# A change to a kernel

A Trainium2 kernel in raw Bass. Each change is traced through the code before it is run; then its result is given, and at the end why.

## The inputs

From the reference program:

~~~python
kernel_name = 'mk_macaron_d1_jaxref_r4_9f8d67'
~~~

The reference program's inputs, by name, type and shape:

~~~text
L0_attn_x: float32 [1, 4096, 256]
L0_attn_Wq: float32 [256, 256]
L0_attn_bq: float32 [256]
L0_attn_Wk: float32 [256, 256]
L0_attn_bk: float32 [256]
L0_attn_Wv: float32 [256, 256]
L0_attn_bv: float32 [256]
L0_attn_Wo: float32 [256, 256]
L0_attn_bo: float32 [256]
L0_ffn_router_weight: float32 [256, 8]
L0_ffn_gate_up_proj: float32 [8, 256, 512]
L0_ffn_gate_up_proj_bias: float32 [8, 512]
L0_ffn_down_proj: float32 [8, 256, 256]
L0_ffn_down_proj_bias: float32 [8, 256]
~~~

## The kernel

This version passes the check below. Parts that the changes do not touch are left out, as marked.

~~~python
from contextlib import ExitStack
import concourse.bass as bass
from concourse import mybir
ALU = mybir.AluOpType
ACT = mybir.ActivationFunctionType
AX = mybir.AxisListType
F32 = mybir.dt.float32
F32R = mybir.dt.float32r
BF16 = mybir.dt.bfloat16
I32 = mybir.dt.int32
U32 = mybir.dt.uint32
P = 128
T, H = 4096, 256
NT = T // P
NG = NT // 2
KC = H // P
E, I = 8, 256
# ... lines 18 to 22 left out
NS = T * TOPK // P + E
NP = NS // 2
FULL = T * TOPK // P + E - 1
RING = 4
QC = 8
QK = QC // 2
NQC = NQ // QC
PAD = 16
LIMIT, ALPHA = 7.0, 1.702
EPS = 1e-5
GLU_LIMIT = 6.9999536
MASKED = -3.0e38
SKIP = 16384.0
# ... lines 36 to 41 stand in the diff
C_P = C_SIN + NT * ROT
C_EPS = C_P + 2
C_E = C_EPS + 1
NCONST = C_E + E
NB = H
Q32, Q64 = 32, 64
# ... lines 48 to 53 stand in the diff
def repeat(eng, count, body):
    body(0)
    with eng.Fori(1, count) as it:
        body(it)
def stages(eng, step):
    for g in range(4):
        step(g, g, 0)
    with eng.Fori(1, NG // 4 - 1) as it:
        for j in range(4):
            step(it * 4 + j, j, it)
    for g in range(NG - 4, NG):
        step(g, g % 4, g // 4)
class Steps:
    def __init__(self, eng, sem, passed):
        self.eng, self.sem, self.passed, self.n, self.done_in_body = eng, sem, passed, 0, 0
    def hold(self):
        self.eng.sem_inc(self.passed, 1)
    def mark(self, ins):
        self.n = self.n + 1
        self.done_in_body += 1
        ins.then_inc(self.sem, 1)
        return self.n
    def need(self, n):
        self.eng.wait_ge(self.sem, n)
    def done(self, ins):
        self.need(self.mark(ins))
# ... lines 80 to 99 left out
def build(nc, x, Wq, bq, Wk, bk, Wv, bv, Wo, bo, Wr, Wup, bup, Wdn, bdn, consts, out):
# ... lines 101 to 103 left out
    def sem(name):
        return ctx.enter_context(nc.semaphore(name))
    def scratch(name, shape, dt=F32):
        return nc.dram_tensor(name, shape, dt).ap()
    with ctx:
# ... lines 109 to 121 left out
        xT = [sb(f"xT_{h}", [P, 2, 2, KC, P], F32R) for h in ("hi", "lo")]
# ... lines 123 to 133 left out
        slot_gate = sb("slot_gate", [P, RING, 2], F32)
# ... lines 135 to 141 left out
        work = sb("work", [P, WORK], F32)
        ps = ctx.enter_context(nc.psum_tensor("ps", [P, 8, 512], F32))
        ident = cst[:, C_ID:C_ID + P]
        def area(at, *shape, dt=F32):
# ... lines 146 to 148 left out
            words = n // 2 if dt is BF16 else n
            assert at + words <= WORK
            v = work[:, at:at + words]
            if dt is not F32:
# ... lines 153 to 170 left out
        xg = area(0, RING, 2, H + 1)
# ... lines 172 to 174 left out
        ysb = area(4616, RING, 2, H)
# ... lines 176 to 194 left out
        bstage = area(2304, NB)
        x_loaded = [sem(f"x_loaded{c}") for c in range(4)]
        consts_loaded = sem("consts_loaded")
        router_loaded = sem("router_loaded")
        out_w_loaded = sem("out_w_loaded")
        raw_loaded = [sem(f"raw_loaded{e}") for e in range(RAW)]
        xn_odd = sem("xn_odd")
        logits_made, logit_T_made, logits_turned_made = sem("logits_made"), sem("logit_T_made"), sem("logits_turned_made")
        raw_hi = sem("raw_hi")
        raw_lo = sem("raw_lo")
        folded = sem("folded")
        up_hi = sem("up_hi")
        qk_loaded, qk_folded, qk_hi, qk_lo = sem("qk_loaded"), sem("qk_folded"), sem("qk_hi"), sem("qk_lo")
# ... lines 208 to 214 stand in the diff
        pool_step = sem("pool_step")
        pool_passed = sem("pool_passed")
        dve_passed = sem("dve_passed")
        class Norm:
            def __init__(self, n):
                s = self.s = lambda name: sem(f"{name}{n}")
                self.var, self.sd, self.norm_in, self.xn = s("var"), s("sd"), s("norm_in"), s("xn")
                self.x_T, self.x_hi, self.x_lo = s("x_T"), s("x_hi"), s("x_lo")
        class Layer(Norm):
            def __init__(self, n):
                super().__init__(n)
                s = self.s
                self.xn_stored = [s(f"xn_stored_{j}") for j in range(2 if n else 4)]
# ... lines 228 to 232 left out
                self.hot_used, self.routed = s("hot_used"), s("routed")
                self.ones_in = s("ones_in")
                self.gathered = [s(f"gathered_{k}") for k in range(RING)]
                self.scattered = [s(f"scattered_{k}") for k in range(RING)]
                self.gu, self.glu, self.act = s("gu"), s("glu"), s("act")
                self.a_T, self.a_hi, self.a_lo = s("a_T"), s("a_hi"), s("a_lo")
                self.y_ps, self.y_sb = s("y_ps"), s("y_sb")
                self.y_loaded = [s(f"y_loaded_{j}") for j in range(4 if n else 2)]
                self.y_used = s("y_used")
        L = [Layer(0), Layer(1)]
        A = Norm(2)
        qk_ps, qk_sb, rot_parts, rot_done = sem("qk_ps"), sem("qk_sb"), sem("rot_parts"), sem("rot_done")
        rot_cos, g_used = sem("rot_cos"), sem("g_used")
        q_stored = [sem("q_stored_a"), sem("q_stored_b")]
        q_loaded = [sem(f"q_loaded_{j}") for j in range(4)]
        mid_pe, mid_dve, m_hi, m_lo = sem("mid_pe"), sem("mid_dve"), sem("m_hi"), sem("m_lo")
        q_T, q_hi, q_lo, o_ps, x_done = sem("q_T"), sem("q_hi"), sem("q_lo"), sem("o_ps"), sem("x_done")
        out_stored = sem("out_stored")
        block = ctx.enter_context(nc.Block())
        x_v = x.rearrange("b (p i) h -> p (b i) h", p=P)
        out_v = out.rearrange("b (p i) h -> p (b i) h", p=P)
        xn_v = [d.rearrange("(p i) h -> p i h", p=P) for d in xn_dram]
# ... lines 255 to 260 stand in the diff
                    area(w, 2, QK, NS * 2, dt=BF16).rearrange("p v k (j r) -> p v k j r", r=2))
        @block.sync
        def _(sp):
            sp.dma_start(cst[:, :], consts).then_inc(consts_loaded, 16)
            def load_x(c):
                sp.dma_start(xs[:, 8 * c:8 * c + 8, :], x_v[:, 8 * c:8 * c + 8, :]).then_inc(x_loaded[c], 16)
            sp.dma_start(up_bias[:, :], bup).then_inc(consts_loaded, 16)
            for c in range(4):
                load_x(c)
            def load_raw(e):
                if e >= RAW:
                    sp.wait_ge(raw_lo, e - RAW + 1)
# ... lines 273 to 279 stand in the diff
                             Wdn[e].rearrange("(c p) f -> p c f", p=P)).then_inc(loaded, 16)
            sp.wait_ge(bias_in, 1)
            sp.wait_ge(iotas_made, 1)
            def load_folded(dst, w, w_bias, loaded):
                sp.dma_start(dst[:, 1, :], w[P:2 * P, :]).then_inc(loaded, 16)
                sp.dma_start(dst[1:P, 0, :], w[1:P, :]).then_inc(loaded, 16)
                sp.dma_start(dst[0:1, 0, :], w_bias.rearrange("(a o) -> a o", a=1)).then_inc(loaded, 16)
            def store_xn(g):
                sp.wait_ge(L[0].xn, g + 1)
                sp.wait_ge(xn_odd, g + 1)
                sp.dma_start(pair(xn_v[0], g)[:, :, 0:H - 1], xn_f[g % 4][:, :, 1:H]).then_inc(L[0].xn_stored[g % 4], 16)
            stored = 0
            for e in range(E):
                while stored < STORES_AHEAD[e]:
                    store_xn(stored)
                    stored += 1
# ... lines 296 to 302 stand in the diff
            sp.dma_start(first_row[:, 1, 0:H], Wv[0:1, :].to_broadcast([P, H])).then_inc(qk_loaded, 16)
            def wait_scattered(n):
                for k in range(RING):
                    sp.wait_ge(L[n].scattered[k], 16 * sum(halves(s) for s in range(k, NP, RING)))
            wait_scattered(0)
            for b in range(2):
                sp.dma_start(ybuf[:, b], pair(y_v[0], b)).then_inc(L[0].y_loaded[b], 16)
            sp.wait_ge(qk_lo, 1)
            load_folded(wv, Wv, bv, out_w_loaded)
            sp.dma_start(wo, Wo.rearrange("(c p) o -> p c o", p=P)).then_inc(out_w_loaded, 16)
            with sp.Fori(0, NG // 2 - 1) as it:
                for b in range(2):
                    g = it * 2 + b
                    sp.wait_ge(L[0].y_used, g + 1)
                    sp.dma_start(ybuf[:, b], pair(y_v[0], g + 2)).then_inc(L[0].y_loaded[b], 16)
            for b in range(2):
                sp.wait_ge(q_stored[b], 16 * (NG // 2))
            sp.wait_ge(g_used, NG)
            for j in range(4):
                sp.dma_start(qin[:, j], pair(q_dram, j)).then_inc(q_loaded[j], 16)
            with sp.Fori(0, NG // 4 - 1) as it:
                for j in range(4):
                    g = it * 4 + j
                    sp.wait_ge(q_T, g + 1)
                    sp.dma_start(qin[:, j], pair(q_dram, g + 4)).then_inc(q_loaded[j], 16)
            wait_scattered(1)
            for j in range(4):
                sp.dma_start(ybuf[:, j], pair(y_v[1], j)).then_inc(L[1].y_loaded[j], 16)
            def finish(g, j, more):
                sp.wait_ge(L[1].y_used, g + 1)
                if more:
                    sp.dma_start(ybuf[:, j], pair(y_v[1], g + 4)).then_inc(L[1].y_loaded[j], 16)
                sp.dma_start(pair(out_v, g), pair(xs, g)).then_inc(out_stored, 16)
            with sp.Fori(0, NG // 4 - 1) as it:
                for j in range(4):
                    finish(it * 4 + j, j, True)
            for j in range(4):
                finish(NG - 4 + j, j, False)
            sp.wait_ge(out_stored, 16 * NG)
        @block.gpsimd
        def _(pool):
            st = Steps(pool, pool_step, pool_passed)
            st.done(nc.gpsimd.memset(wr[:, :, :], 0.0))
            pool.dma_start(wr[:, :, P - E:P], Wr.rearrange("(c p) e -> p c e", p=P)).then_inc(router_loaded, 16)
            numbers_v = numbers[:, :].rearrange("p (n k) -> p n k", k=2)
            def make_iotas():
                for k, (dst, n, pattern, base) in enumerate((
                        (iotaS, P, [[1, P], [0, 2]], 0),
                        (iotaJ, NS, [[1, NS], [0, 2]], 0),
# ... lines 352 to 358 stand in the diff
                for a in range(KC):
                    for f in range(0, dst.shape[-1], H):
                        ins = nc.gpsimd.tensor_tensor(dst[:, a, f:f + H], src[:, a, f:f + H],
                                                      hi[:, a, f:f + H].bitcast(F32), ALU.subtract)
                return ins
            for e in range(E):
                pool.wait_ge(up_hi, KC * (e + 1))
                low(up_w[1][:, :, e, :], raws[e % RAW][:, 0:KC * F].rearrange("p (c f) -> p c f", c=KC), up_w[0][:, :, e, :])
                pool.wait_ge(raw_hi, e + 1)
                low(dn_w[1][:, :, e, :], raws[e % RAW][:, KC * F:KC * (F + H)].rearrange("p (c f) -> p c f", c=KC),
                    dn_w[0][:, :, e, :]).then_inc(raw_lo, 1)
            def experts(n):
                l = L[n]
                for stored in l.xn_stored:
                    pool.wait_ge(stored, 16 * (NG // len(l.xn_stored)))
                pool.wait_ge(l.gates_stored, 16)
                pool.wait_ge(l.hot_used, NQC)
                nc.gpsimd.memset(xg[:, :, :, 0:1], 1.0).then_inc(l.ones_in, 1)
                pool.wait_ge(l.routed, 1)
                def gather(s):
                    k = s % RING
# ... lines 380 to 390 stand in the diff
                                                oob_is_err=False).then_inc(l.scattered[k], 16)
                for s in range(RING):
# ... lines 393 to 399 stand in the diff
                for s in range(NP - 2, NP):
                    scatter(s)
            experts(0)
            pool.wait_ge(qk_hi, 1)
            low(qk_w[1], qk_raw, qk_w[0]).then_inc(qk_lo, 1)
            def first_pass(g, j, it):
                if isinstance(g, int) and g >= NG - 2:
                    return
                v = qk[:, j % 2].rearrange("p u (h j c) -> p u h j c", j=HD // 2, c=2)
                pool.wait_ge(rot_cos, g + 1)
                pool.wait_ge(rot_parts, g + 1)
                r, i = v[:, :, :, 0:ROT, 0], v[:, :, :, 0:ROT, 1]
                nc.gpsimd.tensor_tensor(r, r, rotr, ALU.subtract)
# ... lines 413 to 421 left out
        def _(act):
            def high_up(e, c):
                act.wait_ge(folded, e + 1)
                nc.scalar.activation(up_w[0][:, c, e, :], raws[e % RAW][:, c * F:(c + 1) * F], ACT.Copy).then_inc(up_hi, 1)
            def high_down(e):
                nc.scalar.activation(dn_w[0][:, :, e, :],
                                     raws[e % RAW][:, KC * F:KC * (F + H)].rearrange("p (c f) -> p c f", c=KC),
                                     ACT.Copy).then_inc(raw_hi, 1)
# ... lines 430 to 451 left out
            def span_normalise(g):
# ... lines 453 to 455 left out
                wait(act, L[0].xn_stored[g % 4], 16 * (g // 4))
# ... lines 457 to 459 left out
            def xn_out(l, n, g, b):
                act.wait_ge(l.xn_T, g + 1)
                if n == 1:
                    act.dma_start(pair(xn_v[n], g)[:, :, 0:H - 1], xn_r[:, b, :, 1:H]).then_inc(l.xn_stored[b], 16)
                wait(act, logits_made, n * NG + g - 1)
                nc.scalar.activation(xTf[:, b], ps[:, b, :].rearrange("p (c u t) -> p c u t", u=2, c=KC),
                                     ACT.Copy).then_inc(l.xn_Tsb, 1)
            def logits_out(n):
                act.wait_ge(logits_made, n * NG + NG)
                nc.scalar.activation(logit_T, ps[:, 6, 0:2 * P].rearrange("p (u t) -> p u t", u=2),
                                     ACT.Copy).then_inc(logit_T_made, 1)
            def norm_step(l, n, g, b):
                if n == 1 and not (isinstance(g, int) and g == NG - 1):
                    sqrt_var(l, 1 - b, g + 1)
# ... lines 474 to 480 stand in the diff
            span_normalise(1)
            for g in range(NG):
                if g % 4 == 1 and g + 3 < NG:
                    span_sqrt(g // 4 + 1)
                if g + 2 < NG:
                    span_normalise(g + 2)
                norm_step(L[0], 0, g, g % 2)
                if g in WEIGHTS_AT:
                    high_parts(WEIGHTS_AT[g])
            logits_out(0)
            high_parts(6)
            def gates(n):
# ... lines 493 to 495 left out
                act.wait_ge(l.gated, 1)
                act.dma_start(xn_v[n][:, :, H - 1:H], first_gate[:, :, None],
                              allow_slow_non_contiguous=True).then_inc(l.gates_stored, 16)
                if n == 0:
                    high_parts(7)
                for ch in range(NQC):
                    act.wait_ge(l.hot_tile, ch + 1)
                    if ch >= 2:
                        act.wait_ge(l.hot_used, ch - 1)
                    _, ht, values = hot(ch % 2)
                    nc.scalar.activation(values[:, 1], ht, ACT.Copy, scale=cst[:, C_P:C_P + 1]).then_inc(l.hot_hi, 1)
                    if ch == 1:
# ... lines 508 to 515 stand in the diff
                def a_hi(s, b):
                    act.wait_ge(l.a_T, s + 1)
                    wait(act, l.y_ps, s - 1)
                    n = halves(s)
                    nc.scalar.activation(aTb[b][0][:, 0:n],
                                         ps[:, 6, :].rearrange("p (u c t) -> p u c t", u=2, c=KC)[:, 0:n], ACT.Copy).then_inc(l.a_hi, 1)
                def half_glu(s, b, u):
                    if u == 0:
                        wait(act, l.act, s - 1)
                    act.wait_ge(l.gu, s * 2 + u + 1)
                    nc.scalar.activation(glu[:, b, u, :],
                                         ps[:, 2 + 2 * b + u, :].rearrange("p (f c) -> p f c", c=2)[:, :, 0],
                                         ACT.Gelu_apprx_sigmoid).then_inc(l.glu, 1)
# ... lines 529 to 539 stand in the diff
                        x_hi(s + 1, 1 - b)
                    half_glu(s, b, 0)
                    if halves(s) == 2:
                        half_glu(s, b, 1)
# ... lines 544 to 550 stand in the diff
                def body(it):
                    for d in range(RING):
                        step(it * RING + 1 + d, d, it)
                body(0)
# ... lines 555 to 565 stand in the diff
            nc.scalar.activation(qk_w[0][:, :, :], qk_raw, ACT.Copy).then_inc(qk_hi, 1)
            def xT_high(g, b):
                act.wait_ge(A.x_T, g + 1)
                nc.scalar.activation(xT[0][:, b], ps[:, b, :].rearrange("p (u c t) -> p u c t", u=2, c=KC),
                                     ACT.Copy).then_inc(A.x_hi, 1)
            def qk_out(g, b, k):
                wait(act, q_stored[b], 16 * k)
                wait(act, g_used, g - 1)
                for u in range(2):
                    act.wait_ge(qk_ps, g * 2 + u + 1)
                    ins = nc.scalar.activation(qk[:, b, u, :], ps[:, 2 + 2 * b + u, :], ACT.Copy)
                ins.then_inc(qk_sb, 1)
            def scale_cos(g, b):
                act.wait_ge(qk_sb, g + 1)
                for u in range(2):
                    w = qk[:, b, u, :].rearrange("p (h j c) -> p h j c", j=HD // 2, c=2)
                    ins = nc.scalar.activation(w[:, :, 0, :], w[:, :, 0, :], ACT.Copy,
# ... lines 583 to 587 left out
            def first_pass(g, j, it):
                b, static = j % 2, isinstance(g, int)
                if not (static and g >= NG):
                    wait(act, g_used, g - 3)
# ... lines 592 to 606 left out
            def q_high(g, b):
                act.wait_ge(q_T, g + 1)
                nc.scalar.activation(xT[0][:, b], ps[:, 2 + b, :].rearrange("p (u c t) -> p u c t", u=2, c=KC),
                                     ACT.Copy).then_inc(q_hi, 1)
# ... lines 611 to 613 left out
            nc.scalar.activation(qk_w[0][:, :, 0:H], ps[:, 4, :].rearrange("p (a o) -> p a o", a=KC),
                                 ACT.Copy).then_inc(m_hi, 1)
            q_high(2, 0)
            sqrt_var(L[1], 0, 0)
            def second_pass(g, j, it):
                b = j % 2
                static = isinstance(g, int)
# ... lines 621 to 628 left out
        def _(pe):
            def transpose4(bank, src, n=2):
                for u in range(n):
                    for c in range(KC):
                        k = (u * KC + c) * P
                        ins = nc.tensor.transpose(ps[:, bank, k:k + P], src[:, u, c * P:(c + 1) * P], ident)
# ... lines 635 to 645 left out
            def xn_transpose(l, g):
                pe.wait_ge(l.xn, g + 1)
                src = xn_r[:, g % 2] if l is L[1] else xn_f[g % 4]
                for u in range(2):
                    if l is L[0] and u == 1:
                        pe.wait_ge(xn_odd, g + 1)
                    for c in range(KC):
                        k = (c * 2 + u) * P
                        ins = nc.tensor.transpose(ps[:, g % 2, k:k + P], src[:, u, c * P:(c + 1) * P], ident)
# ... lines 655 to 664 left out
            def logits_turned(n):
                pe.wait_ge(logit_T_made, n + 1)
                by_tile = ps[:, 4, 0:NT * E].rearrange("p (g u e) -> p u g e", u=2, e=E)
                for u in range(2):
                    ins = nc.tensor.transpose(by_tile[:, u], logit_T[:, u, :], ident)
# ... lines 670 to 677 left out
            def route(l):
# ... lines 679 to 684 left out
                for c in range(NQC):
# ... lines 686 to 694 left out
                    if c == 0:
                        pe.wait_ge(l.name_col, 1)
                        nc.tensor.matmul(ps[0:1, 5, 0:P], name_col[:, 0:1], ident, start=True,
                                         stop=True).then_inc(l.names_T, 1)
            def keep_running(count):
                for _ in range(count):
                    nc.tensor.transpose(ps[:, 4, 0:P], ident, ident)
            names = [[pe.alloc_register(f"expert_{k}{u}") for u in range(2)] for k in range(RING)]
            def experts(l):
                keep_running(50)
                pe.wait_ge(l.routed, 1)
                pe.wait_ge(raw_lo, E)
                pe.wait_ge(raw_hi, E)
                pe.wait_ge(l.ones_in, 1)
                def load_names(s, k):
                    pe.load(names[k], expert[0:1, bass.ds(s * 2, 2)])
# ... lines 711 to 721 stand in the diff
                                      up_w[1][:, c, bass.ds(e, 1), :], c == KC - 1, start=c == 0)
                    ins.then_inc(l.gu, 1)
                def a_transpose(s, b):
                    pe.wait_ge(l.act, s + 1)
                    wait(pe, l.a_lo, s)
# ... lines 727 to 735 stand in the diff
                                          dn_w[0][:, c, bass.ds(e[u], 1), :], dn_w[1][:, c, bass.ds(e[u], 1), :],
                                          c == KC - 1)
                    ins.then_inc(l.y_ps, 1)
                def step(s, d, it):
                    b, last = (1 + d) % 2, isinstance(s, int) and s + 1 >= NP
                    if not last:
                        x_transpose(s + 1, 1 - b, (d + 2) % RING, it + (d + 2) // RING)
                    e = named((d + 1) % RING)
                    up(s, b, 0, e[0])
                    if not last:
                        load_names(s + 1, (d + 2) % RING)
                    if halves(s) == 2:
                        up(s, b, 1, e[1])
                    a_transpose(s - 1, 1 - b)
                    if not (isinstance(s, int) and s < 2):
# ... lines 751 to 758 stand in the diff
                up(0, 0, 1, e[1])
                pe.wait_ge(bias_split, 1)
                def body(it):
# ... lines 762 to 772 stand in the diff
            def a_in(g, j):
                pe.wait_ge(A.xn, g + 1)
                transpose4(j % 2, xn_a[:, j]).then_inc(A.x_T, 1)
            def project(g, b):
                for u in range(2):
                    o = ps[:, 2 + 2 * b + u, :]
                    if u == 0:
                        pe.wait_ge(A.x_lo, g + 1)
                    for c in range(KC):
                        ins = product(o, xT[0][:, b, u, c, :], xT[1][:, b, u, c, :], qk_w[0][:, c, :], qk_w[1][:, c, :],
                                      c == KC - 1, start=c == 0)
                    ins.then_inc(qk_ps, 1)
            def key_sums(g, j, first=False, last=False):
# ... lines 786 to 792 left out
            def first_pass(g, j, it):
                static = isinstance(g, int)
# ... lines 795 to 798 left out
                if static and g == 0:
                    keep_running(12)
                if not (static and g < 3):
                    key_sums(g - 3, (j + 1) % 4, first=static and g == 3, last=static and g == NG + 2)
            keep_running(80)
# ... lines 804 to 824 left out
            def attend(g, b):
                for u in range(2):
                    o = ps[:, 4 + b, u * H:(u + 1) * H]
                    if u == 0:
                        wait(pe, x_done, g - 1)
# ... lines 830 to 832 left out
                    for a in range(KC):
                        ins = product(o, xT[0][:, b, u, a, :], xT[1][:, b, u, a, :], qk_w[0][:, a, 0:H],
# ... lines 835 to 841 left out
            def second_pass(g, j, it):
                b, static = j % 2, isinstance(g, int)
# ... lines 844 to 857 left out
        def _(dve):
# ... lines 859 to 865 left out
            def make_select():
                st.done(v.tensor_tensor(rows, ident[:, 0:E + 1], ident[:, Q32:Q32 + E + 1], ALU.add))
                st.done(v.tensor_tensor(rows, rows, ident[:, Q64:Q64 + E + 1], ALU.add))
                st.done(v.tensor_copy(select[:, :, :], rows[:, :, None].to_broadcast([P, E + 1, P])))
                st.done(v.tensor_scalar(not_first, cst[:, C_P:C_P + 1], 1.0, -1.0, ALU.min, ALU.mult))
            def split_biases():
                dve.wait_ge(bias_loaded, 16 * 6)
                st.done(v.tensor_copy(biases[:, :], bstage))
                st.done(v.tensor_tensor(bstage, bstage, biases[:, :], ALU.subtract))
                for q in (Q32, Q64):
                    st.done(v.tensor_copy(biases[q:q + 32, :], bstage[q:q + 32]))
                st.done(v.tensor_tensor(bstage[Q64:Q64 + 32], bstage[Q64:Q64 + 32], biases[Q64:Q64 + 32, :], ALU.subtract))
                v.tensor_copy(biases[Q64:Q64 + 32, :], bstage[Q64:Q64 + 32]).then_inc(bias_split, 1)
            def shift_up_bias():
# ... lines 880 to 886 stand in the diff
                v.tensor_tensor(w[:, 1, :], w[:, 1, :], row, ALU.subtract)
                return v.scalar_tensor_tensor(out=w[:, 0, :], in0=row, scalar=not_first, in1=w[:, 0, :],
                                              op0=ALU.mult, op1=ALU.add)
            mv = [[sbmv[:, 4 * b + 2 * u:4 * b + 2 * u + 2] for u in range(2)] for b in range(2)]
            def moment(b, c):
                return sbmv[:, 4 * b:4 * b + 4].rearrange("p (u c) -> p u c", c=2)[:, :, c]
            def moments(l, g, b):
                st.hold()
                for u in range(2):
                    ins = v.bn_stats(bst[:, b, u, :], xs[:, bass.ds(g * 2 + u, 1), :].rearrange("p a h -> p (a h)"))
                st.done(ins)
                st.hold()
                for u in range(2):
                    ins = v.bn_aggr(mv[b][u], bst[:, b, u, :])
                ins.then_inc(l.var, 1)
            def inverse(l, g, b):
                dve.wait_ge(l.sd, g + 1)
                return st.mark(v.reciprocal(small[:, 12 + 2 * b:14 + 2 * b], small[:, 8 + 2 * b:10 + 2 * b]))
            def normalise(l, dst, g, b, inverted):
                st.need(inverted)
                for u in range(2):
                    ins = v.tensor_scalar(dst[:, u, 0:H], xs[:, bass.ds(g * 2 + u, 1), :].rearrange("p a h -> p (a h)"),
                                          mv[b][u][:, 0:1], small[:, 12 + 2 * b + u:13 + 2 * b + u],
                                          ALU.subtract, ALU.mult)
                ins.then_inc(l.xn, 1)
            def scale_and_shift(l, g, b):
                wait(dve, l.xn, g - 1)
# ... lines 914 to 963 left out
            def span_normalise(g):
                c, t = g // 4, 2 * (g % 4) + 1
                dve.wait_ge(L[0].norm_in, c + 1)
                wait(dve, L[0].xn_T, g - 3)
                wait(dve, L[0].xn_stored[g % 4], 16 * (g // 4))
# ... lines 969 to 1003 left out
            def route(n):
# ... lines 1005 to 1018 left out
                v.tensor_tensor(small[:, 16:16 + NT], top[:, 1, :], top[:, 0, :], ALU.subtract).then_inc(l.gap, 1)
# ... lines 1020 to 1060 left out
                st.done(v.scalar_tensor_tensor(out=nam[:, 1, :], in0=ps[:, 3, NS:2 * NS], scalar=float(NQ // 2),
                                               in1=nam[:, 1, :], op0=ALU.mult, op1=ALU.add))
                st.done(v.tensor_scalar(nam[:, 0, :], nam[:, 1, :], 0.0, SKIP, ALU.is_equal, ALU.mult))
                v.scalar_tensor_tensor(out=sidx[:, :], in0=nam[:, 1, :], scalar=-1.0, in1=nam[:, 0, :],
                                       op0=ALU.add, op1=ALU.add)
                st.done(v.tensor_scalar(gidx[:, :], nam[:, 1, :], -1.0, 0.0, ALU.add, ALU.max))
                st.done(v.tensor_single_scalar(gidx[:, :], gidx[:, :], 1, ALU.logical_shift_right))
                dve.wait_ge(l.names, 1)
                v.engine_nop().then_inc(l.routed, 1)
                st.done(v.tensor_single_scalar(parity[:, :], sidx[:, :], 1, ALU.bitwise_and))
                st.done(v.tensor_copy(second[:, :], parity[:, :]))
                st.done(v.tensor_scalar(sign[:, :], second[:, :], -1.0, 0.5, ALU.mult, ALU.add))
                st.done(v.tensor_scalar(second[:, :], second[:, :], 0.5, None, ALU.mult))
# ... lines 1074 to 1086 stand in the diff
                def a_lo(s, b):
                    dve.wait_ge(l.a_hi, s + 1)
                    n = halves(s)
                    v.tensor_tensor(aTb[b][1][:, 0:n],
                                    ps[:, 6, :].rearrange("p (u c t) -> p u c t", u=2, c=KC)[:, 0:n],
                                    aTb[b][0][:, 0:n].bitcast(F32), ALU.subtract).then_inc(l.a_lo, 1)
                def clip(s, b, u):
                    if u == 0:
                        wait(dve, l.act, s)
                    dve.wait_ge(l.glu, s * 2 + u + 1)
                    return v.tensor_scalar(upv[:, u, :],
                                           ps[:, 2 + 2 * b + u, :].rearrange("p (f c) -> p f c", c=2)[:, :, 1],
                                           1.0 - LIMIT, 1.0 + LIMIT, ALU.max, ALU.min)
                def activate(s, b, between=None):
                    n = halves(s)
                    ins = clip(s, b, 0)
                    if between is not None:
                        between()
                    if n == 2:
                        ins = clip(s, b, 1)
# ... lines 1107 to 1113 stand in the diff
                    if not (isinstance(s, int) and s + 1 >= NP):
                        x_lo(s + 1, 1 - b, (d + 2) % RING)
                    activate(s, b)
                    a_lo(s - 1, 1 - b)
                def body(it):
                    for d in range(RING):
                        step(it * RING + 1 + d, d)
                st.loop((NP - 1) // RING, RING, body)
# ... lines 1122 to 1129 stand in the diff
                def add(c):
                    return v.tensor_tensor(pair(xs, g), pair(xs, g), ybuf[:, j, :, c, :], ALU.add)
                first = st.mark(add(0))
                if between is not None:
                    between()
                st.need(first)
                add(1).then_inc(l.y_used, 1)
            route(0)
            experts(L[0])
            def xT_low(g, b):
                dve.wait_ge(A.x_hi, g + 1)
                v.tensor_tensor(xT[1][:, b], ps[:, b, :].rearrange("p (u c t) -> p u c t", u=2, c=KC),
                                xT[0][:, b].bitcast(F32), ALU.subtract).then_inc(A.x_lo, 1)
            def rotate(g, b):
                dve.wait_ge(qk_sb, g + 1)
                wait(dve, rot_done, g)
# ... lines 1146 to 1150 left out
            def rotate_whole(g, b):
# ... lines 1152 to 1161 left out
                v.tensor_tensor(r, r, rotr, ALU.subtract)
                v.tensor_tensor(i, i, roti, ALU.add).then_inc(rot_done, 1)
            def first_pass(g, j, it):
                b, static = j % 2, isinstance(g, int)
# ... lines 1166 to 1186 left out
            def q_low(g, b):
                dve.wait_ge(q_hi, g + 1)
                v.tensor_tensor(xT[1][:, b], ps[:, 2 + b, :].rearrange("p (u c t) -> p u c t", u=2, c=KC),
                                xT[0][:, b].bitcast(F32), ALU.subtract).then_inc(q_lo, 1)
# ... lines 1191 to 1198 left out
            v.tensor_tensor(qk_w[1][:, :, 0:H], ps[:, 4, :].rearrange("p (a o) -> p a o", a=KC),
                            qk_w[0][:, :, 0:H].bitcast(F32), ALU.subtract).then_inc(m_lo, 1)
# ... lines 1201 to 1207 left out
            def second_pass(g, j, it):
                b, static = j % 2, isinstance(g, int)
# ... lines 1210 to 1213 left out
                wait(dve, l1.xn_stored[b], 16 * k)
# ... lines 1215 to 1264 left out
~~~

## The check

Each version is built for the chip and then run in the instruction-level simulator with its race detector on. The run must end, and the outputs must be finite and agree with the reference within bounds. A version can fail by a data race, a semaphore race, a deadlock, NaN or inf, wrong values, a read of memory that it has not written, or a refusal by the build. The simulator fills memory that was never written with NaN and refuses most reads of bytes that still belong to an earlier tile. The race detector takes semaphore waits and drains, with what follows from them, as order. Queue order serves between TensorE's matmuls and transposes, except in the row-tile case below; on another engine it does not order a compute instruction's write after an earlier compute instruction's read, whatever the distance. It also counts as data races, when nothing orders them, two engines on one PSUM bank and 32-partition quadrant, reads included; two matmuls from different row tiles of one tiling mode into one bank and quadrant; and two Pool instructions in which different Q7 cores both read or both write the same 16 partitions, the cores being counted from each operand's start partition. A wait on an engine's compute instruction covers its earlier compute instructions. Most reads of SBUF or PSUM bytes last written under another tensor's name are refused, padding included.

## Change 1, to the kernel above

~~~diff
--- before.py
+++ after.py
@@ -36,6 +36,7 @@
 WEIGHTS_AT = {3: 0, 6: 1, 9: 2, 11: 3, 13: 4, 15: 5}
 STORES_AHEAD = {0: 0, 1: 1, 2: 3, 3: 6, 4: 8, 5: 10, 6: 12, 7: 15}
 RAW = 3
+SPLIT = 16
 C_ID, C_UP, C_BLK = 0, P, 2 * P
 C_COS = 3 * P
 C_SIN = C_COS + NT
@@ -48,6 +49,10 @@
 WORK = 8192
 def halves(s):
     return min(2, FULL - 2 * s) if isinstance(s, int) else 2
+def turned(s):
+    return s + 2
+def evicted(s, u):
+    return s + 1 if isinstance(s, int) and s < NP - 3 else NP - 3 + 2 * (s - NP + 3) + u + 1
 def wait(eng, sem, n):
     if not (isinstance(n, int) and n <= 0):
         eng.wait_ge(sem, n)
@@ -208,7 +213,7 @@
         bias_in = sem("bias_in")
         bias_loaded = sem("bias_loaded")
         bias_split = sem("bias_split")
-        bias_zeroed = sem("bias_zeroed")
+        first_tile_in = sem("first_tile_in")
         consts_made = sem("consts_made")
         iotas_made = sem("iotas_made")
         dve_step = sem("dve_step")
@@ -255,6 +260,8 @@
         y_v = [d.rearrange("(p i k) h -> p i k h", p=P, k=TOPK) for d in y_dram]
         def pair(v, g):
             return v[:, bass.ds(g * 2, 2)]
+        def y_bank(s):
+            return {NP - 3: 0, NP - 1: 1}.get(s, 7) if isinstance(s, int) else 7
         def hot(b):
             h, j, w = ((0, 512, 800), (6208, 6720, 1376))[b]
             return (area(h, QK, P, 2, dt=BF16), area(j, QK, NS, 2, dt=BF16),
@@ -273,7 +280,8 @@
                 up = raws[e % RAW][:, 0:KC * F].rearrange("p (c f) -> p c f", c=KC)
                 loaded = raw_loaded[e % RAW]
                 sp.dma_start(up[:, 1, :], Wup[e, P:2 * P, :]).then_inc(loaded, 16)
-                sp.dma_start(up[1:P, 0, :], Wup[e, 1:P, :]).then_inc(loaded, 16)
+                sp.dma_start(up[SPLIT:P, 0, :], Wup[e, SPLIT:P, :]).then_inc(loaded, 16)
+                sp.dma_start(up[1:SPLIT, 0, :], Wup[e, 1:SPLIT, :]).then_inc(loaded, 16)
                 sp.dma_start(up[0:1, 0, :], up_bias[e:e + 1, :]).then_inc(loaded, 16)
                 sp.dma_start(first_rows[e % RAW], Wup[e, 0:1, :].to_broadcast([P, F])).then_inc(loaded, 16)
                 sp.dma_start(raws[e % RAW][:, KC * F:KC * (F + H)].rearrange("p (c f) -> p c f", c=KC),
@@ -296,7 +304,7 @@
                 load_raw(e)
             for g in range(stored, NG):
                 store_xn(g)
-            sp.wait_ge(L[0].routed, 1)
+            sp.wait_ge(L[0].x_T, turned(RING))
             for w, w_bias, c in ((Wq, bq, 0), (Wk, bk, H)):
                 load_folded(qk_raw[:, :, c:c + H], w, w_bias, qk_loaded)
                 sp.dma_start(first_row[:, 0, c:c + H], w[0:1, :].to_broadcast([P, H])).then_inc(qk_loaded, 16)
@@ -352,7 +360,7 @@
                         (numbers_v, NQ // 2, [[2, NQ // 2], [1, 2]], 1))):
                     st.done(nc.gpsimd.iota(iint[:, 0:n * 2], pattern=pattern, base=base, channel_multiplier=0))
                     st.done(nc.gpsimd.tensor_copy(dst[:, :, :], iint[:, 0:n * 2].rearrange("p (a b) -> p a b", b=2)))
-            nc.gpsimd.memset(bstage, 0.0).then_inc(bias_zeroed, 1)
+            st.mark(nc.gpsimd.memset(bstage, 0.0))
             make_iotas()
             pool.sem_inc(iotas_made, 1)
             def low(dst, src, hi):
@@ -380,11 +388,11 @@
                     for u in range(halves(s)):
                         pool.indirect_dma_start(xg[:, k, u, 1:H + 1], None, xn_dram[n],
                                                 bass.IndirectOffsetOnAxis(ap=gidx[:, 2 * s + u:2 * s + u + 1], axis=0)
-                                                ).then_inc(l.gathered[k], 16)
+                                                ).then_inc(first_tile_in if s == 0 and u == 0 else l.gathered[k], 16)
                 def scatter(s):
                     k = s % RING
-                    pool.wait_ge(l.y_sb, s + 1)
                     for u in range(halves(s)):
+                        pool.wait_ge(l.y_sb, evicted(s, u))
                         pool.indirect_dma_start(y_dram[n],
                                                 bass.IndirectOffsetOnAxis(ap=sidx[:, 2 * s + u:2 * s + u + 1], axis=0),
                                                 ysb[:, k, u, :], None, bounds_check=T * TOPK - 1,
@@ -393,7 +401,7 @@
                     gather(s)
                 for s in range(NP):
                     if s + RING < NP:
-                        pool.wait_ge(l.x_lo, s + 1)
+                        pool.wait_ge(l.x_lo, turned(s))
                         gather(s + RING)
                     if s >= 2:
                         scatter(s - 2)
@@ -474,7 +482,7 @@
                 xn_out(l, n, g, b)
             span_sqrt(0)
             span_normalise(0)
-            act.wait_ge(bias_zeroed, 1)
+            act.wait_ge(pool_step, 1)
             for q in (0, Q32, Q64):
                 act.dma_start(bstage[q:q + E, :], bdn).then_inc(bias_loaded, 16)
                 act.dma_start(bstage[q + E:q + E + 1, :], bo.rearrange("(a o) -> a o", a=1)).then_inc(bias_loaded, 16)
@@ -508,8 +516,13 @@
                         act.wait_ge(l.names_T, 1)
                         nc.scalar.activation(expert[:, :], ps[0:1, 5, 0:NS], ACT.Copy).then_inc(l.names, 1)
             def experts(l):
+                def x_hi_tile(b, u):
+                    act.wait_ge(l.x_T, u + 1)
+                    nc.scalar.activation(xT[0][:, b, u],
+                                         ps[:, 5 * u, 0:KC * P].rearrange("p (c t) -> p c t", c=KC),
+                                         ACT.Copy).then_inc(l.x_hi, 1)
                 def x_hi(s, b):
-                    act.wait_ge(l.x_T, s + 1)
+                    act.wait_ge(l.x_T, turned(s))
                     n = halves(s)
                     nc.scalar.activation(xT[0][:, b, 0:n],
                                          ps[:, b, :].rearrange("p (u c t) -> p u c t", u=2, c=KC)[:, 0:n], ACT.Copy).then_inc(l.x_hi, 1)
@@ -529,11 +542,13 @@
                 def y_out(s, k, rounds):
                     act.wait_ge(l.y_ps, s + 1)
                     wait(act, l.scattered[k], 32 * rounds)
-                    act.wait_ge(l.x_lo, s + 1)
+                    act.wait_ge(l.act, s + 1)
+                    late = isinstance(s, int) and s >= NP - 3
                     for u in range(halves(s)):
-                        ins = nc.scalar.activation(ysb[:, k, u, :], ps[:, 7, u * H:(u + 1) * H], ACT.Copy,
+                        ins = nc.scalar.activation(ysb[:, k, u, :], ps[:, y_bank(s), u * H:(u + 1) * H], ACT.Copy,
                                                    scale=slot_gate[:, k, u:u + 1])
-                    ins.then_inc(l.y_sb, 1)
+                        if late or u == 1:
+                            ins.then_inc(l.y_sb, 1)
                 def step(s, d, it):
                     b = (1 + d) % 2
                     if not (isinstance(s, int) and s + 1 >= NP):
@@ -544,7 +559,8 @@
                     a_hi(s - 1, 1 - b)
                     if not (isinstance(s, int) and s < 2):
                         y_out(s - 2, (d + 3) % RING, it - (d == 0))
-                x_hi(0, 0)
+                x_hi_tile(0, 0)
+                x_hi_tile(0, 1)
                 half_glu(0, 0, 0)
                 x_hi(1, 1)
                 half_glu(0, 0, 1)
@@ -555,11 +571,21 @@
                 body(1)
                 with act.Fori(2, (NP - 1) // RING) as it:
                     body(it)
-                for s in range((NP - 1) // RING * RING + 1, NP):
+                for s in range((NP - 1) // RING * RING + 1, NP - 2):
                     step(s, (s - 1) % RING, (s - 1) // RING)
-                y_out(NP - 2, (NP - 2) % RING, (NP - 2) // RING)
+                def y_last(s):
+                    y_out(s, s % RING, s // RING)
+                x_hi(NP - 1, 1)
+                half_glu(NP - 2, 0, 0)
+                a_hi(NP - 3, 1)
+                y_last(NP - 4)
+                half_glu(NP - 2, 0, 1)
+                y_last(NP - 3)
+                a_hi(NP - 2, 0)
+                half_glu(NP - 1, 1, 0)
+                y_last(NP - 2)
                 a_hi(NP - 1, 1)
-                y_out(NP - 1, (NP - 1) % RING, (NP - 1) // RING)
+                y_last(NP - 1)
             gates(0)
             experts(L[0])
             act.wait_ge(qk_folded, 1)
@@ -711,11 +737,21 @@
                 def named(k):
                     return [pe.snap(r, min_val=0, max_val=E - 1) for r in names[k]]
                 def x_transpose(s, b, k, rounds):
-                    pe.wait_ge(l.gathered[k], 32 * rounds + 16 * halves(s))
+                    pe.wait_ge(l.gathered[k], 32 * rounds + 16 * (1 if k == 0 else halves(s)))
                     transpose4(b, xg[:, k], halves(s)).then_inc(l.x_T, 1)
+                def x_transpose_tile(u):
+                    if u == 0:
+                        pe.wait_ge(first_tile_in, 16 * (2 if l is L[1] else 1))
+                    else:
+                        pe.wait_ge(l.gathered[0], 16)
+                    for c in range(KC):
+                        ins = nc.tensor.transpose(ps[:, 5 * u, c * P:(c + 1) * P], xg[:, 0, u, c * P:(c + 1) * P], ident)
+                    ins.then_inc(l.x_T, 1)
                 def up(s, b, u, e):
-                    if u == 0:
-                        pe.wait_ge(l.x_lo, s + 1)
+                    if isinstance(s, int) and s == 0:
+                        pe.wait_ge(l.x_lo, u + 1)
+                    elif u == 0:
+                        pe.wait_ge(l.x_lo, turned(s))
                     o = ps[:, 2 + 2 * b + u, :]
                     for c in range(KC):
                         ins = product(o, xT[0][:, b, u, c, :], xT[1][:, b, u, c, :], up_w[0][:, c, bass.ds(e, 1), :],
@@ -727,9 +763,10 @@
                     transpose4(6, act_v[:, b], halves(s)).then_inc(l.a_T, 1)
                 def down(s, b, e):
                     pe.wait_ge(l.a_lo, s + 1)
-                    wait(pe, l.y_sb, s)
+                    if y_bank(s) == 7:
+                        wait(pe, l.y_sb, min(s, NP - 3) if isinstance(s, int) else s)
                     for u in range(halves(s)):
-                        o = ps[:, 7, u * H:(u + 1) * H]
+                        o = ps[:, y_bank(s), u * H:(u + 1) * H]
                         bias(o, e[u])
                         for c in range(KC):
                             ins = product(o, aTb[b][0][:, u, c, :], aTb[b][1][:, u, c, :],
@@ -751,8 +788,9 @@
                         down(s - 2, b, named((d + 3) % RING))
                 load_names(0, 0)
                 load_names(1, 1)
-                x_transpose(0, 0, 0, 0)
-                keep_running(12)
+                x_transpose_tile(0)
+                keep_running(6)
+                x_transpose_tile(1)
                 e = named(0)
                 up(0, 0, 0, e[0])
                 x_transpose(1, 1, 1, 0)
@@ -762,11 +800,23 @@
                     for d in range(RING):
                         step(it * RING + 1 + d, d, it)
                 repeat(pe, (NP - 1) // RING, body)
-                for s in range((NP - 1) // RING * RING + 1, NP):
+                for s in range((NP - 1) // RING * RING + 1, NP - 2):
                     step(s, (s - 1) % RING, (s - 1) // RING)
-                down(NP - 2, 0, named((NP - 2) % RING))
+                def down_last(s):
+                    down(s, s % 2, named(s % RING))
+                x_transpose(NP - 1, 1, (NP - 1) % RING, (NP - 1) // RING)
+                e = named((NP - 2) % RING)
+                up(NP - 2, 0, 0, e[0])
+                load_names(NP - 1, (NP - 1) % RING)
+                a_transpose(NP - 3, 1)
+                down_last(NP - 4)
+                up(NP - 2, 0, 1, e[1])
+                down_last(NP - 3)
+                a_transpose(NP - 2, 0)
+                up(NP - 1, 1, 0, named((NP - 1) % RING)[0])
+                down_last(NP - 2)
                 a_transpose(NP - 1, 1)
-                down(NP - 1, 1, named((NP - 1) % RING))
+                down_last(NP - 1)
             layer_norm_loop(L[0])
             route(L[0])
             experts(L[0])
@@ -880,7 +930,7 @@
                 odd = up_bias[:, :].rearrange("e (f c) -> e f c", c=2)[:, :, 1]
                 v.tensor_scalar(odd, odd, 1.0, None, ALU.add).then_inc(bias_in, 1)
             def fold(e):
-                dve.wait_ge(raw_loaded[e % RAW], 80 * (e // RAW + 1))
+                dve.wait_ge(raw_loaded[e % RAW], 96 * (e // RAW + 1))
                 fold_rows(raws[e % RAW][:, 0:KC * F].rearrange("p (c f) -> p c f", c=KC),
                           first_rows[e % RAW]).then_inc(folded, 1)
             def fold_rows(w, row):
@@ -1074,13 +1124,19 @@
                 if n == 0:
                     split_biases()
             def experts(l):
-                def x_lo(s, b, k):
-                    dve.wait_ge(l.x_hi, s + 1)
-                    n = halves(s)
-                    for u in range(n):
+                def gates_in(s, k):
+                    for u in range(halves(s)):
                         v.scalar_tensor_tensor(out=slot_gate[:, k, u:u + 1], in0=xg[:, k, u, H:H + 1],
                                                scalar=sign[:, bass.ds(s * 2 + u, 1)],
                                                in1=second[:, bass.ds(s * 2 + u, 1)], op0=ALU.mult, op1=ALU.add)
+                def x_lo_tile(b, u):
+                    dve.wait_ge(l.x_hi, u + 1)
+                    v.tensor_tensor(xT[1][:, b, u], ps[:, 5 * u, 0:KC * P].rearrange("p (c t) -> p c t", c=KC),
+                                    xT[0][:, b, u].bitcast(F32), ALU.subtract).then_inc(l.x_lo, 1)
+                def x_lo(s, b, k):
+                    dve.wait_ge(l.x_hi, turned(s))
+                    n = halves(s)
+                    gates_in(s, k)
                     v.tensor_tensor(xT[1][:, b, 0:n],
                                     ps[:, b, :].rearrange("p (u c t) -> p u c t", u=2, c=KC)[:, 0:n],
                                     xT[0][:, b, 0:n].bitcast(F32), ALU.subtract).then_inc(l.x_lo, 1)
@@ -1107,7 +1163,10 @@
                     st.done(ins)
                     v.scalar_tensor_tensor(out=act_v[:, b, 0:n], in0=glu[:, b, 0:n], scalar=GLU_LIMIT,
                                            in1=upv[:, 0:n, :], op0=ALU.min, op1=ALU.mult).then_inc(l.act, 1)
-                x_lo(0, 0, 0)
+                x_lo_tile(0, 0)
+                dve.wait_ge(l.x_hi, 2)
+                gates_in(0, 0)
+                x_lo_tile(0, 1)
                 activate(0, 0, lambda: x_lo(1, 1, 1))
                 def step(s, d):
                     b = (1 + d) % 2
@@ -1122,8 +1181,12 @@
                 if l is L[0]:
                     dve.wait_ge(qk_loaded, 16 * 9)
                     fold_rows(qk_raw, first_row[:, 0, :]).then_inc(qk_folded, 1)
-                for s in range((NP - 1) // RING * RING + 1, NP):
+                for s in range((NP - 1) // RING * RING + 1, NP - 2):
                     step(s, (s - 1) % RING)
+                x_lo(NP - 1, 1, (NP - 1) % RING)
+                activate(NP - 2, 0, lambda: a_lo(NP - 3, 1))
+                a_lo(NP - 2, 0)
+                activate(NP - 1, 1)
                 a_lo(NP - 1, 1)
             def combine(l, g, j, k, between=None):
                 dve.wait_ge(l.y_loaded[j], 16 * (k + 1))
~~~

### Trace

1. Hunks in order.
- SPLIT=16; `turned(s)`=s+2; `evicted(s,u)`, a count for `y_sb`.
- Semaphore `bias_zeroed` is removed and `first_tile_in` added.
- `y_bank`: PSUM bank 0, 1 or 7.
- `load_raw`: one weight DMA becomes two (`raw_loaded`, 96 per load instead of 80).
- SP waits `x_T` instead of `routed` before the q/k loads.
- Pool: the `bstage` memset becomes `st.mark`. `first_tile_in` takes the first gather; scatter waits per half; gather waits `turned(s)`.
- ACT: `wait_ge(pool_step, 1)` before the `bstage` DMAs; `x_hi_tile` reads banks 0 and 5; `y_out` reads `y_bank` and waits `l.act`; the tail is unrolled.
- PE: `x_transpose_tile`, `up`, `down` and the tail.
- DVE: `fold` waits 96; `gates_in`, `x_lo_tile` and the tail.

2. Constants. The residual adds use `c` = 0 and 1 of TOPK, so TOPK=2 fits. That gives NS=72, NP=36, FULL=71, halves(35)=1, (NP-1)//RING=8. Loops cover s=1..32, the new ranges give s=33, and the tails take 34 and 35.

3. Raw loads. Rows 16..127, 1..15 and 0 plus `up[:,1]` cover every row once. Six DMAs of 16 per load make 96, and `fold` waits `96 * (e // RAW + 1)`. This closes.

4. The `x_T`, `x_hi` and `x_lo` counts. Tile 0 gives 1, tile 1 gives 2, s=1 gives 3, s=35 gives 37, equal to `turned(35)`. `up(0,..,u)` waits u+1, and each later s waits `turned(s)` at u=0. Equal counts on all engines.

5. Gathers. `first_tile_in` gets s=0, u=0; `gathered[0]` gets 16 for u=1, then 32 per later round. At s=4, rounds=1, the wait is 32+16=48, and the supply is 16+32=48. At s=32 the wait is 272 and the supply 16+8·32=272. For k=3, s=35: 256+16=272, which matches 8·32+16. `first_tile_in` reaches 16 in layer 0 and 32 in layer 1, as waited. Can s=4's gather refill slot 0 too early? It waits `x_lo` 2; tile 1's `x_lo` follows `gates_in(0,0)` on DVE and, through `x_hi` and `x_T`, both transposes. Closed.

6. Bank 5 for tile 1. Earlier use: `ps[0:1, 5, 0:NS]` is read by ACT before `l.names`; DVE waits `l.names` before `l.routed`; PE waits `l.routed`. The next writer is `up(1,1,1)` (bank 2+2+1=5), after `up(0,0,1)` waited `x_lo` 2, so both readers are done. Bank 0 is rewritten by `x_transpose(2,0)` after PE waited `x_lo` 1 in `up(0,0,0)`. `keep_running(6)` writes bank 4, which is neither. Closed.

7. `slot_gate`. Does `y_out` still follow `gates_in(s)`? It waits `l.act` s+1, and `gates_in(s)` precedes that `activate` on DVE. The overwrite by `gates_in(s)` against the read in `y_out(s-4)`: `x_hi(s)` is issued in ACT step s-1, `y_out(s-4)` in step s-2, so DVE's wait on `x_hi` covers it. For s=35, `y_out(31)` is in step 33, before `x_hi(35)`. Closed.

8. Tail PSUM. `down(33)` writes bank 0; its last readers are `x_hi(34)` and `x_lo(34)`, and `up(34,0,0)` waited `x_lo` 36 first. `down(35)` writes bank 1 after `up(35)` waited 37. `down(34)` writes bank 7 after `y_sb`>=min(34,33)=33, which is `y_out(32)`. `up(35)` writes bank 4; its s=33 readers finished before `act` 34, waited in `a_transpose(33)`. Closed.

9. `y_sb`. For s<33 there is one increment at u=1, so s=32 gives 33. Then s=33 gives 34, 35; s=34 gives 36, 37; s=35 gives 38. `evicted` yields 34, 35, 36, 37, 38. Closed.

10. Tail for a cycle. PE: transpose 35, up(34,0), a_transpose(33), down(32), up(34,1), down(33), a_transpose(34), up(35), down(34), a_transpose(35), down(35). `down(33)` needs `a_lo(33)`, which DVE issues after `clip(34,0)` and needs only glu 69 and `a_hi(33)`. ACT has both before `y_last(32)`. `half_glu(34,0,1)` needs `up(34,1)`, behind `down(32)`, which needs `y_sb` 32 from step 33. `a_hi(34)` needs `y_ps` 33, `a_hi(35)` 34; both come earlier in PE order. No cycle.

11. SP's wait on `x_T`>=6 needs s=4's transpose, which rests on Pool gathers and not on later SP work. DVE wants `qk_loaded` only after its loop. Closed.

12. The `bstage` wait. Pool begins with `st = Steps(pool, pool_step, pool_passed)` and `st.done(nc.gpsimd.memset(wr[:, :, :], 0.0))`. `mark` does `ins.then_inc(self.sem, 1)`, so `pool_step` becomes 1 with the `wr` memset. Then come the `wr` DMA and definitions only (`make_iotas` is not called yet). Then `st.mark(nc.gpsimd.memset(bstage, 0.0))` is the second mark and takes `pool_step` to 2. ACT does `act.wait_ge(pool_step, 1)` and issues `act.dma_start(bstage[q:q + E, :], bdn)` and the `bo` rows. Does that wait cover the memset? No: value 1 is met by the `wr` memset alone, and the `bstage` memset comes after it in Pool's stream.

13. Is there another path from the memset to those DMAs? The next Pool signals are the iota marks and `iotas_made`, which SP awaits for later weight loads and stores. Before the DMAs ACT has issued `span_sqrt(0)` and `span_normalise(0)`, which by their names depend on variances from `xs`; their full bodies, and the start of the DVE stream, are left out. In the printed lines nothing there awaits Pool. The old `bias_zeroed` wait was the dedicated edge, and it is gone. The memset covers all partitions, the DMAs write 9 rows at 0, 32 and 64: the same bytes, two writers, two agents. The Trainium skill's overview says engines run in parallel and synchronise only through semaphores. If the memset landed late it would also zero the biases, but timing probably has it finish first, so the values may well come out right; the detector goes by order, not by time.

14. Ranking. One fault stands: an unordered write pair on `bstage` early in the run, before any expert work. The remaining hunks close on counts and banks. Forecast: a data race between Pool's `bstage` memset and ACT's bias DMAs; the only doubt is an ordering edge in the left-out lines.

Verdict before the run: it fails with a data race (chance of passing: 8 in 100).

### Result

The version failed with a data race.

~~~text
RaceCondition: Single-core race (core 0)
WRITE(work) without proper synchronization with prior op WRITE(work) which is Pool instruction #7, but this WRITE is only synchronized with Pool instructions through #5. The current op is SDMA packets on HWDGE queue of Activation (qActDynamicHW) engines 0,1,2,3,4,5,6,7 (#0 on engine 0).
Prior Instruction I-388 :  PL Memset out=[dt.float32@work_set+2304:[[8192, 128], [1, 256]]] mode=Const constant=0  update:S[pool_step]++1
Current Instruction I-1623 : ACT DMACopy wait:S[pool_step]>=1 out=[dt.float32@work_set+2304:[[8192, 8], [1, 256]]] in=[dt.float32@L0_ffn_down_proj_bias_set:[[256, 8], [1, 256]]] queue=qActDynamicHW mode=Copy oob_is_err=True cce_op=AluOpType.bypass single_packet=False ant_dge_precooked=True  update:S[bias_loaded]+=16
~~~

## Trying a fix

Steps 12 and 13 found this fault. The prior op, Pool #7, is the `bstage` memset at `work` offset 2304; coverage through #5 is all that ACT's `S[pool_step]>=1` supplies. The second mark must be awaited, so the wait needs 2.

~~~diff
--- before.py
+++ after.py
@@ -483,5 +483,5 @@
             span_sqrt(0)
             span_normalise(0)
-            act.wait_ge(pool_step, 1)
+            act.wait_ge(pool_step, 2)
             for q in (0, Q32, Q64):
                 act.dma_start(bstage[q:q + E, :], bdn).then_inc(bias_loaded, 16)
~~~

The `wr` memset takes `pool_step` to 1 and the `bstage` memset to 2, so the new wait orders all the bias DMAs after the zeroing. The iota marks that follow are uncounted, but Pool makes them after the two counted increments, so no semaphore race should arise. Pool needs nothing from ACT to reach 2, so no cycle appears. The remaining risk is a second fault in the expert tail or first tile that this early race hid. Chance of passing: 89 in 100.

The patched version passed the check.

The run confirms that awaiting the second mark orders the bias DMAs after the memset, and that no further fault shows in this check; the patched version was not run on a chip. The patch cures the fault, adds no order beyond what the old `bias_zeroed` wait gave, and gives up no part of the change. The other hunks passed together; no run tested one alone.

## Why change 1 failed

`mark` adds one per instruction, so a wait on `pool_step` covers an instruction only if its value is at least that instruction's ordinal among the marks. Before the change `bias_zeroed` had one producer, the `bstage` memset, so a wait for 1 was enough.

On a chip the hazard is real: the engines are ordered only through semaphores, and a memset landing after the DMAs would zero the biases. How often that would happen was not measured.

The trace in hindsight. The forecast was right. Step 12 decided it by counting the marks against the wait. Recounted and holding: NP 36, a gather wait of 272 for slot 0 at s=32, `y_sb` reaching 38, and bank 4 for `up(35)`. Step 13 rested on the left-out body of `span_sqrt`, most of that of `span_normalise` and the left-out start of the DVE stream; the result shows that no ordering edge there covers the memset. Its remark that timing probably has the memset finish first is a guess, not measured. The other hunks, closed in steps 3 to 11, stand in the patched version, which passed.

To carry over. When a dedicated semaphore is replaced by a shared step counter, count every earlier increment of that counter and check that the wait value is at least the ordinal of the instruction it must cover.
